# A change to a kernel

A Trainium2 kernel in raw Bass. Each change is traced through the code before it is run; then its result is given, and at the end why.

## The inputs

From the reference program:

~~~python
kernel_name = 'mk_decoder_preln_d1_seqx_r8_e9bd60'
~~~

The reference program's inputs, by name, type and shape:

~~~text
x: float32 [16, 56, 512]
ctx_4096: float32 [16, 1500, 512]
L0_attn_wq: float32 [512, 512]
L0_attn_wk: float32 [512, 128]
L0_attn_wv: float32 [512, 128]
L0_attn_wo: float32 [512, 512]
L0_xattn_Wq_d: float32 [512, 64]
L0_xattn_W_qk: float32 [64, 512]
L0_xattn_Wkv_d: float32 [512, 32]
L0_xattn_Wv_u: float32 [32, 512]
L0_ffn_gate: float32 [8, 16]
L0_ffn_kernel: float32 [512, 512]
L0_ffn_bias: float32 [512]
L0_ffn_lora_A: float32 [16, 32, 512]
L0_ffn_lora_B: float32 [16, 512, 32]
L0_ffn_lora_A_shared: float32 [32, 512]
L0_ffn_lora_B_shared: float32 [512, 32]
~~~

## The kernel

This version passes the check below. Parts that the changes do not touch are left out, as marked.

~~~python
from contextlib import ExitStack
import concourse.bass as bass
from concourse import mybir
F32 = mybir.dt.float32
F32R = mybir.dt.float32r
ALU = mybir.AluOpType
ACT = mybir.ActivationFunctionType
AX = mybir.AxisListType
B, S, D = 16, 56, 512
PAIRS = B // 2
SLOT = 64
CH = D // 128
G, R, HD = 8, 4, 16
H, L = 16, 32
LQ = D // 8
NK = 1500
KT = NK // 4
KC = 125
KG = KT // KC
HN = H * S
HALF = HN // 2
ROWT = HN // 128
KP = NK // 3
PIECES = ROWT * 3
RANK, NL = 32, 16
EPS = 1e-5
NEG = -1e30
PR = 8
STB = 3
GROUPS = 2 * KG
ADDS = 4 * KG - 1
LOOP_BODIES = 2
FIRST_LOOPED, LAST_LOOPED = 1, 6
IDENT_MADE, MASKS_MADE, PADS_MADE, ALL_MADE = 2, 6, 12, 14
PIECES_IN = [3, 3, 3, 3, 0, 0, 0, 3, 3, 0, 3, 0]
STEPS = [
    [("L0", "n"), ("N0", "n"), ("A", "a"), ("M", 2), ("T1", "n"), ("M", 1)],
    [("CT", "a"), ("K", "n"), ("M", 2)],
    [("Q1", "n"), ("M", 3)],
    [("S0", "n"), ("M", 1), ("S1", "n"), ("S2", "n"), ("S3", "n")],
    [("MT", "m"), ("SE0", "n"), ("A", "b"), ("SE1", "n"), ("SN0", "n")],
    [("CT", "b"), ("SN1", "n")],
    [("V", "n"), ("P0", "n"), ("P1", "n"), ("M", 1), ("P2", "n"), ("P3", "n"), ("XC", "f"), ("M", 2)],
    [("O1", "n"), ("M", 1), ("Y", "f"), ("M", 2)],
    [("DN", "f"), ("M", 1), ("W1", "n"), ("M", 1), ("DT", "f"), ("N1", "n")],
    [("T2", "n"), ("YT", "f"), ("CQ", "n"), ("M", 2)],
    [("N2", "f"), ("H0", "n"), ("M", 1), ("T3", "f"), ("H1", "n"), ("M", 1), ("F1", "f")],
    [("MT", "o"), ("H2", "n"), ("H3", "n"), ("F2", "f")],
]
BANK = {"A": (0, 1), "T1": 0, "CT": (0, 1), "K": 0, "Q1": 1, "S0": 0, "S1": 1, "S2": 0, "S3": 1, "MT": 1,
        "V": 1, "P0": 0, "P1": 1, "P2": 0, "P3": 1, "O1": 0, "Y": 1, "W1": 0, "DN": 1, "DT": 1, "YT": 1,
        "T2": 0, "CQ": 0, "T3": 0, "H0": 1, "H1": 1, "F1": 0, "F2": 0, "H2": 0, "H3": 1}
def steps_of(i, g):
    done = sum(PIECES_IN[g // GROUPS * GROUPS:g + 1])
    done += sum(w for h in range(g // GROUPS * GROUPS, g) for name, w in STEPS[h] if name == "M")
    for name, w in STEPS[g]:
        if name == "M":
            if 2 * i + g // GROUPS < B:
                yield name, range(done, done + w)
            done += w
            continue
        n = {"n": i + 1, "f": i - 1, "a": 2 * i + 1, "b": 2 * i + 2, "m": 2 * i, "o": 2 * i + 1}[w]
        if 0 <= n < (PAIRS if w in "nf" else B):
            yield name, n
def pieces_within(g):
    done = sum(PIECES_IN[g // GROUPS * GROUPS:g])
    done += sum(w for h in range(g // GROUPS * GROUPS, g) for name, w in STEPS[h] if name == "M")
    return range(done, done + PIECES_IN[g])
def decoder_layer(nc, x, ctx_t, wq, wk, wv, wo, wq_d, w_qk, wkv_d, wv_u, gate_t, kern, bias,
                  lora_a, lora_b, lora_as, lora_bs, out):
    with ExitStack() as stack:
        rates = {}
        def sb(name, shape, dt=F32):
            return stack.enter_context(nc.sbuf_tensor(name, shape, dt))
        def bank(name):
            return stack.enter_context(nc.psum_tensor(name, [128, 512], F32))
        def sem(name, per_pair):
            s = stack.enter_context(nc.semaphore(name))
            rates[s.name] = per_pair * LOOP_BODIES
            return s
        ctx_sb = sb("ctx_sb", [128, 2, CH, NK])
        wq_sb = sb("wq_sb", [128, CH, D])
        wk_sb = sb("wk_sb", [128, CH, 128])
        wv_sb = sb("wv_sb", [128, CH, 128])
        wo_sb = sb("wo_sb", [128, R, D])
        wqd_sb = sb("wqd_sb", [128, CH, LQ])
        wkv_sb = sb("wkv_sb", [128, CH, L])
        wqk_sb = sb("wqk_sb", [96, H, 3, L])
        wvu_sb = sb("wvu_sb", [128, D])
        kern_sb = sb("kern_sb", [128, CH, D])
# ... lines 91 to 95 left out
        p_ring = sb("p_ring", [KC, PR, HALF])
        acc = sb("acc", [KC, 2, H, 128])
# ... lines 98 to 105 left out
        xnt = sb("xnt", [128, CH, 128])
        qt = sb("qt", [128, R, 128])
# ... lines 108 to 131 left out
        g8 = sb("g8", [128, PAIRS])
        gkron = sb("gkron", [128, PAIRS, 8])
        spare = ctx_sb[:, 1, :, :].rearrange("p c k -> p (c k)")
        lora_raw = [spare[:, 0:2048], spare[:, 2048:4096]]
# ... lines 136 to 141 left out
        a_eff = nc.dram_tensor("a_eff", [PAIRS, D, RANK], F32).ap()
        b_eff = nc.dram_tensor("b_eff", [PAIRS, RANK, D], F32).ap()
        x_in = [sem(f"x_in{n}", 16) for n in range(2)]
        ctx_in = [sem(f"ctx_in{n}", 16) for n in range(2)]
        ab_in = sem("ab_in", 32)
        for s in x_in + ctx_in:
            rates[s.name] = 32
        w_attn = sem("w_attn", 0)
        w_cross = sem("w_cross", 0)
        w_ffn = sem("w_ffn", 0)
        raw_in = sem("raw_in", 0)
        eff_out = sem("eff_out", 0)
        cst_in = [sem(f"cst_in{n}", 0) for n in range(4)]
        for s in cst_in:
            rates[s.name] = 16 * 12
        m_in = [sem(f"m_in{n}", 32) for n in range(2)]
        y_out = sem("y_out", 32)
        pool_c = sem("pool_c", 0)
        dve_c = sem("dve_c", 0)
# ... lines 161 to 167 left out
        exp_done = sem("exp_done", 48)
        pv_done = sem("pv_done", 12)
        ox_sb = sem("ox_sb", 4)
        acc_done = sem("acc_done", 4 * ADDS)
        mx_done = sem("mx_done", 2 * PIECES)
        red_done = sem("red_done", 2 * PIECES)
        nm_step = sem("nm_step", 2 * 3)
        ps = {}
        for name in BANK:
            ps[name] = sem("ps_" + name, 2 if name in ("A", "CT", "MT") else 1)
        t1_sb = sem("t1_sb", 1)
        k_sb = sem("k_sb", 2)
        v_sb = sem("v_sb", 4)
        q1_sb = sem("q1_sb", 1)
        s1_sb = sem("s1_sb", 4)
        soft = sem("soft", 4)
# ... lines 184 to 186 left out
        o1_sb = sem("o1_sb", 1)
# ... lines 188 to 191 left out
        a_f = sem("a_f", 2)
# ... lines 193 to 202 left out
        def step_bank(name, n):
            b = BANK[name]
            return mi_ps[b[n % 2] if isinstance(b, tuple) else b]
        def lora_bank(q):
            return [*st_ps, *mx_ps, pv_ps][q % 6]
        block = stack.enter_context(nc.Block())
        def counter(at):
            def due(s, count):
                assert count > 0
                return count if at[0] is None else at[0] * rates[s.name] + count
            return due
        def run_bodies(eng, at, body):
            body(0)
            with eng.Fori(0, (LAST_LOOPED - FIRST_LOOPED + 1) // LOOP_BODIES) as rnd:
                at[0] = rnd
                for i in range(FIRST_LOOPED, FIRST_LOOPED + LOOP_BODIES):
                    body(i)
                at[0] = None
            for i in range(LAST_LOOPED + 1, PAIRS + 1):
                body(i)
        @block.sync
        def _(sp):
# ... lines 225 to 227 left out
            def pair_index(n):
                return n if at[0] is None else at[0] * LOOP_BODIES + n
            def batch_index(b):
                return b if at[0] is None else at[0] * (2 * LOOP_BODIES) + b
            def load_x(n):
                if n >= 2:
                    sp.wait_ge(ln[1], due(ln[1], 4 * (n - 2) + 1))
                for h in range(2):
                    dma(x_sb[h * SLOT:h * SLOT + S, n % 2, :], x[pair_index(n), h]).then_inc(x_in[n % 2], 16)
            def load_ctx(b):
                if b >= 2:
                    sp.wait_ge(ps["A"], due(ps["A"], b - 1))
                dma(ctx_sb[:, b % 2, :, :],
                    ctx_t[batch_index(b)].rearrange("(p c) k -> p c k", c=CH)).then_inc(ctx_in[b % 2], 16)
            def load_ab(n):
                dma(a_sb[:, :, 0:RANK],
                    a_eff[pair_index(n)].rearrange("(c p) r -> p c r", p=128)).then_inc(ab_in, 16)
                dma(b_sb[0:RANK, :], b_eff[pair_index(n)]).then_inc(ab_in, 16)
            def spread_ct(b):
                for part, dst in ((0, 0), (1, L), (0, 2 * L)):
                    if dst == 0:
                        sp.wait_ge(a_hi, due(a_hi, b + 1))
                    if dst == L:
                        sp.wait_ge(a_lo, due(a_lo, b + 1))
                    for t in range(4):
                        dma(c_st[dst:dst + L, b % 4, t * KT:(t + 1) * KT].bitcast(F32),
                            ct_hl[t * L:(t + 1) * L, part, :].bitcast(F32)).then_inc(cst_in[b % 4], 16)
            def spread_m(b):
                sp.wait_ge(mt_sb, due(mt_sb, b + 1))
                for part in range(2):
                    dma(q_st[96 + part:97 + part, b // 2 % 2, b % 2, :].bitcast(F32)
                        .rearrange("a (j p) -> a j p", p=128),
                        m_t[part * ROWT:(part + 1) * ROWT, :]).then_inc(m_in[b % 2], 16)
            def store_y(n):
                sp.wait_ge(f2_sb, due(f2_sb, n + 1))
                for h in range(2):
                    dma(out[pair_index(n), h], x3n[h * SLOT:h * SLOT + S, :]).then_inc(y_out, 16)
            sp.wait_ge(dve_c, due(dve_c, 1))
            load_x(0)
            for c in range(2):
                dma(wq_sb[:, 2 * c:2 * c + 2, :], wq[c * 256:(c + 1) * 256, :].rearrange("(c p) n -> p c n", p=128))\
                    .then_inc(w_attn, 16)
            dma(wk_sb[:, :, :], wk.rearrange("(c p) n -> p c n", p=128)).then_inc(w_attn, 16)
            dma(wv_sb[:, :, :], wv.rearrange("(c p) n -> p c n", p=128)).then_inc(w_attn, 16)
            dma(wkv_sb[:, :, :], wkv_d.rearrange("(p c) n -> p c n", c=CH)).then_inc(w_cross, 16)
            load_ctx(0)
            dma(wo_sb[:, :, :], wo.rearrange("(r p) n -> p r n", p=128)).then_inc(w_attn, 16)
            dma(wqd_sb[:, :, :], wq_d.rearrange("(c p) n -> p c n", p=128)).then_inc(w_cross, 16)
            for k in range(3):
                dma(wqk_sb[0:LQ, :, k, :], w_qk.rearrange("p (h l) -> p h l", l=L)).then_inc(w_cross, 16)
            for t in range(4):
                dma(wvu_sb[t * L:(t + 1) * L, :], wv_u).then_inc(w_cross, 16)
            for k in range(2):
                dma(lora_raw[k], (lora_a, lora_b)[k].rearrange("n (e f) r -> (n e) (f r)", e=8)).then_inc(raw_in, 16)
            dma(g8[:, :], gate_t).then_inc(raw_in, 16)
            spread_ct(0)
            sp.wait_ge(lora_ps, due(lora_ps, 8))
            load_ctx(1)
            dma(kern_sb[:, :, :], kern.rearrange("(c p) n -> p c n", p=128)).then_inc(w_ffn, 16)
            sp.wait_ge(pool_c, due(pool_c, PADS_MADE))
            dma(a_sb[:, :, RANK:2 * RANK], lora_as.rearrange("(c p) r -> p c r", p=128)).then_inc(w_ffn, 16)
            dma(b_sb[RANK:2 * RANK, :], lora_bs).then_inc(w_ffn, 16)
            dma(b_sb[2 * RANK:2 * RANK + 1, :], bias).then_inc(y_out, 16)
            sp.wait_ge(eff_out, due(eff_out, 32))
            def body(i):
                if 2 * i + 2 < B:
                    load_x(i + 1)
                    load_ctx(2 * i + 2)
                for g in range(2 * GROUPS):
                    for name, n in steps_of(i, g):
                        if name == "A":
                            spread_ct(n)
                            if n % 2 and n + 2 < B:
                                load_ctx(n + 2)
                        elif name == "MT":
                            spread_m(n)
                        elif name == "Y":
                            load_ab(n)
                        elif name == "F2":
                            store_y(n)
            run_bodies(sp, at, body)
            sp.wait_ge(y_out, due(y_out, 32 * PAIRS + 16))
        @block.tensor
        def _(pe):
            at = [None]
            due = counter(at)
            mm = pe.matmul
            def four_transposes(bank_, src):
                for c in range(4):
                    last = pe.transpose(bank_[:, c * 128:(c + 1) * 128], src[:, c * 128:(c + 1) * 128], ident[:, :])
                return last
            def step(name, n, i=0, g=0):
                if name == "M":
                    for p in n:
                        maxima(2 * i + g // GROUPS, p)
                if name not in BANK:
                    return
                o = step_bank(name, n)
# ... lines 326 to 332 left out
                        last = mm(o[:, 0:128], wk_sb[:, c, :], xnt[:, c, :], start=(c == 0), stop=(c == CH - 1))
                elif name == "V":
                    if n:
                        pe.wait_ge(mt_sb, due(mt_sb, 2 * n - 1))
                    for c in range(CH):
                        last = mm(o[:, 0:128], xnt[:, c, :], wv_sb[:, c, :], start=(c == 0), stop=(c == CH - 1))
                elif name == "Q1":
                    if n:
                        pe.wait_ge(ct_sb, due(ct_sb, 2 * n))
                    for r in range(R):
                        for c in range(CH):
                            last = mm(o[:, r * 128:(r + 1) * 128], wq_sb[:, c, r * 128:(r + 1) * 128],
                                      xnt[:, c, :], start=(c == 0), stop=(c == CH - 1))
                elif name in ("S0", "S1", "S2", "S3"):
                    r = int(name[1])
                    if r == 0:
                        pe.wait_ge(q1_sb, due(q1_sb, n + 1))
                        pe.wait_ge(k_sb, due(k_sb, 2 * n + 2))
                    if r >= 2:
                        pe.wait_ge(s1_sb, due(s1_sb, 4 * n + r - 1))
# ... lines 353 to 366 left out
                elif name == "O1":
                    pe.wait_ge(pt_sb, due(pt_sb, 4 * n + 4))
                    for b in range(2):
                        for g in range(G // 2):
                            last = mm(o[g * 32:(g + 1) * 32, b * 256:(b + 1) * 256], vhat[:, b, g, :],
                                      p1t[:, g, :, b * SLOT:(b + 1) * SLOT], start=True, stop=True)
                elif name == "W1":
                    pe.wait_ge(o1_sb, due(o1_sb, n + 1))
                    for r in range(R):
                        last = mm(o[:, :], qt[:, r, :], wo_sb[:, r, :], start=(r == 0), stop=(r == R - 1))
                elif name == "T2":
                    pe.wait_ge(ln[1], due(ln[1], 4 * n + 4))
                    last = four_transposes(o, xn)
                elif name == "CQ":
                    pe.wait_ge(t2_sb, due(t2_sb, n + 1))
                    for c in range(CH):
# ... lines 383 to 395 left out
                    if k == 3 and n == 0:
                        pe.wait_ge(qh_lo, due(qh_lo, 2))
                    for h in range(4):
                        head = 4 * k + h
                        last = mm(o[0:96, h * 2 * S:(h + 1) * 2 * S], wqk_sb[:, head, :, :].rearrange("p k l -> p (k l)"),
                                  cqt[:, :].rearrange("p (b s) -> p b s", b=2)[:, :, 0:S], start=True, stop=True)
                elif name == "A":
                    if n % 2:
                        pe.wait_ge(qh_lo, due(qh_lo, 2 * n + 2))
                    elif n:
                        pe.wait_ge(s1_sb, due(s1_sb, 2 * n + 3))
                    pe.wait_ge(ctx_in[slot], due(ctx_in[slot], 16 * (n // 2 + 1)))
                    for c in range(CH):
                        for t in range(4):
                            last = mm(o[t * L:(t + 1) * L, 0:KT], wkv_sb[:, c, :],
                                      ctx_sb[:, slot, c, t * KT:(t + 1) * KT], start=(c == 0), stop=(c == CH - 1))
                elif name == "CT":
                    pe.wait_ge(a_f, due(a_f, n + 1))
                    for k in range(KG):
                        last = pe.transpose(o[0:KC, k * 128:(k + 1) * 128], ct_f[:, k * KC:(k + 1) * KC], ident[:, :])
                elif name == "MT":
                    if n % 2 == 0 and n + 2 < B:
# ... lines 418 to 425 left out
                elif name == "Y":
                    if n >= PAIRS - 2:
                        pe.wait_ge(mt_sb, due(mt_sb, B - PAIRS + 1 + n))
                    pe.wait_ge(ox_sb, due(ox_sb, 4 * n + 4))
                    for h in range(H):
# ... lines 431 to 433 left out
                elif name == "DN":
                    pe.wait_ge(yu_sb, due(yu_sb, n + 1))
                    pe.wait_ge(acc_done, due(acc_done, 4 * ADDS * (n + 1)))
                    for t in range(4):
                        last = mm(o[t * L:(t + 1) * L, :], ones[0:KC, :], acc[:, slot, t:H:4, :], start=True, stop=True)
# ... lines 439 to 452 left out
                elif name == "F1":
                    pe.wait_ge(t3_sb, due(t3_sb, n + 1))
                    pe.wait_ge(ab_in, due(ab_in, 32 * (n + 1)))
                    for c in range(CH):
                        last = mm(o[0:2 * RANK, 0:128], a_sb[:, c, :], xnt[:, c, :],
                                  start=(c == 0), stop=(c == CH - 1))
                elif name == "F2":
                    if n + 2 < PAIRS:
                        pe.wait_ge(qh_lo, due(qh_lo, 4 * n + 11))
                    pe.wait_ge(f1_sb, due(f1_sb, n + 1))
                    for c in range(CH):
                        mm(o[:, :], xnt[:, c, :], kern_sb[:, c, :], start=(c == 0), stop=False)
                    last = mm(o[:, :], ax_t[:, :], b_sb[:, :], start=False, stop=True)
                last.then_inc(ps[name], 1)
            def scores(b, g, t):
                unit = b * 24 + g * 4 + t
                half, k = g // KG, g % KG
                if g == 0 and t == 0:
                    pe.wait_ge(m_in[b % 2], due(m_in[b % 2], 32 * (b // 2 + 1)))
                if unit >= STB:
                    pe.wait_ge(exp_done, due(exp_done, unit - STB + 1))
                mm(st_ps[unit % STB][0:KC, 0:HALF], c_st[:, b % 4, t * KT + k * KC:t * KT + (k + 1) * KC],
                   q_st[:, b // 2 % 2, b % 2, half * HALF:(half + 1) * HALF],
                   start=True, stop=True).then_inc(st_done, 1)
            def sums(b, g):
                half, k = g // KG, g % KG
                pe.wait_ge(exp_done, due(exp_done, b * 24 + g * 4 + 4))
                if g == 0:
                    pe.wait_ge(ct_sb, due(ct_sb, b + 1))
                if k == 0 and b * 2 + half:
                    pe.wait_ge(ox_sb, due(ox_sb, b * 2 + half))
                for t in range(4):
                    unit = b * 24 + g * 4 + t
                    last = mm(pv_ps[t * L:(t + 1) * L, 0:HALF], c_nat[:, b % 4, k, t * L:(t + 1) * L],
                              p_ring[:, unit % PR, :], start=(k == 0), stop=(k == KG - 1))
                last.then_inc(pv_done, 1)
            def maxima(b, p):
                j, k = p // 3, p % 3
                if p == 0:
                    pe.wait_ge(cst_in[b % 4], due(cst_in[b % 4], 16 * 12 * (b // 4 + 1)))
                if k == 0:
                    pe.wait_ge(qh_lo, due(qh_lo, 4 * (b // 2) + ((j + 1) * 128 - 1) // (4 * S) + 1))
                if b * PIECES + p >= 2:
                    pe.wait_ge(red_done, due(red_done, b * PIECES + p - 1))
                mm(mx_ps[(b * PIECES + p) % 2][:, 0:KP], q_st[0:96, b // 2 % 2, b % 2, j * 128:(j + 1) * 128],
                   c_st[0:96, b % 4, k * KP:(k + 1) * KP], start=True, stop=True).then_inc(mx_done, 1)
            def lora_factors():
                pe.wait_ge(raw_in, due(raw_in, 16 * 3))
                pe.wait_ge(dve_c, due(dve_c, 4))
                for q in range(8):
                    if q >= 6:
                        pe.wait_ge(lora_sb, due(lora_sb, q - 5))
                    mm(lora_bank(q)[0:64, :], gkron[:, :, :].rearrange("p i e -> p (i e)"),
                       lora_raw[q // 4][:, q % 4 * 512:(q % 4 + 1) * 512], start=True, stop=True)\
                        .then_inc(lora_ps, 1)
            pe.wait_ge(pool_c, due(pool_c, IDENT_MADE))
            step("T1", 0)
            pe.wait_ge(w_attn, due(w_attn, 16 * 5))
            step("K", 0)
            step("Q1", 0)
            pe.wait_ge(w_cross, due(w_cross, 16 * 9))
            pe.wait_ge(dve_c, due(dve_c, 3))
            pe.wait_ge(pool_c, due(pool_c, PADS_MADE))
            pe.wait_ge(k_sb, due(k_sb, 2))
            step("A", 0)
            pe.wait_ge(a_f, due(a_f, 1))
            for name in ("S0", "S1", "S2", "S3"):
                step(name, 0)
            pe.wait_ge(s1_sb, due(s1_sb, 4))
            step("V", 0)
            step("CT", 0)
            lora_factors()
            for name in ("P0", "P1", "P2", "P3", "O1", "W1", "T2", "CQ", "H0", "H1", "H2", "H3"):
                step(name, 0)
            pe.wait_ge(w_ffn, due(w_ffn, 16 * 3))
            pe.wait_ge(y_out, due(y_out, 16))
            pe.wait_ge(lora_sb, due(lora_sb, 8))
            pe.wait_ge(pool_c, due(pool_c, ALL_MADE))
            def body(i):
                for g in range(2 * GROUPS):
                    part, gg = g // GROUPS, g % GROUPS
                    bs, bm = 2 * i - 1 + part, 2 * i + part
                    todo = pieces_within(g) if bm < B else []
                    bl, gl = (bs, gg - 1) if gg else (bs - 1, GROUPS - 1)
                    for t in range(4):
                        if 0 <= bs < B:
                            scores(bs, gg, t)
                        for p in todo[t:t + 1]:
                            maxima(bm, p)
                        if t == 1 and 0 <= bl < B:
                            sums(bl, gl)
                    for name, n in steps_of(i, g):
                        step(name, n, i, g)
            run_bodies(pe, at, body)
        @block.scalar
        def _(act):
            at = [None]
            due = counter(at)
            def copy(dst, src, scale=1.0):
                return act.activation(dst, src, ACT.Copy, scale=scale)
            def step(name, n, i=0, g=0):
# ... lines 554 to 614 left out
                elif name == "T3":
                    copy(xnt[:, :, :].rearrange("p c s -> p (c s)"), o[:, :]).then_inc(t3_sb, 1)
                elif name == "F1":
                    copy(ax_t[0:2 * RANK, :], o[0:2 * RANK, 0:128]).then_inc(f1_sb, 1)
            def exponentials(b, g):
                half = g // KG
                for t in range(4):
                    unit = b * 24 + g * 4 + t
                    act.wait_ge(st_done, due(st_done, unit + 1))
                    old = unit - PR
                    if old >= 0:
                        act.wait_ge(pv_done, due(pv_done, old // 4 + 1))
                        act.wait_ge(acc_done, due(acc_done, old // 12 * ADDS + max(old % 12, 1)))
                    act.activation(p_ring[:, unit % PR, :], st_ps[unit % STB][0:KC, 0:HALF], ACT.Exp,
                                   scale=float(L) ** -0.5).then_inc(exp_done, 1)
            def out_of_sums(b, half):
                act.wait_ge(pv_done, due(pv_done, b * 6 + half * KG + KG))
                if b % 2 == 0 and half == 0 and b:
                    act.wait_ge(ps["Y"], due(ps["Y"], b // 2))
                copy(ox[:, half * 8:half * 8 + 8, b % 2, :],
                     pv_ps[:, 0:HALF].rearrange("p (h s) -> p h s", h=8)).then_inc(ox_sb, 1)
            act.wait_ge(dve_c, due(dve_c, 2))
            for name in ("T1", "Q1", "A", "V", "CT", "SE0", "SE1"):
                step(name, 0)
            for q in range(8):
                act.wait_ge(lora_ps, due(lora_ps, q + 1))
                copy(lora_eff[q // 4][:, q % 4 * 512:(q % 4 + 1) * 512], lora_bank(q)[0:64, :]).then_inc(lora_sb, 1)
            act.wait_ge(lora_sb, due(lora_sb, 8))
            for k, dst in enumerate((a_eff, b_eff)):
                act.dma_start(dst.rearrange("i (e f) r -> (i e) (f r)", e=8), lora_eff[k][:, 0:2048])\
                    .then_inc(eff_out, 16)
            for name in ("P0", "P1", "P2", "P3", "O1", "T2", "CQ", "H0", "H1", "H2", "H3"):
                step(name, 0)
            act.wait_ge(eff_out, due(eff_out, 32))
            def body(i):
                for g in range(2 * GROUPS):
                    part, gg = g // GROUPS, g % GROUPS
                    bs = 2 * i - 1 + part
                    if 0 <= bs < B:
                        exponentials(bs, gg)
                    bl, gl = (bs, gg - 1) if gg else (bs - 1, GROUPS - 1)
                    if 0 <= bl < B and gl % KG == KG - 1:
                        out_of_sums(bl, gl // KG)
                    for name, n in steps_of(i, g):
                        step(name, n, i, g)
            run_bodies(act, at, body)
        @block.vector
        def _(ve):
            at = [None]
            due = counter(at)
            def statistics(which, n, src):
                s = ln[which]
                k = (3 * n, 4 * n + 1, 5 * n + 2)[which]
                ve.bn_stats(stats[:, which, 0:6], src).then_inc(s, 1)
                ve.wait_ge(s, due(s, k + 1))
                ve.tensor_copy(stats[:, which, 6:7], eps_col[:, :])
                ve.bn_aggr(mv[:, which, :], stats[:, which, 0:6]).then_inc(s, 1)
            def normalise(which, n, src, dst):
                ve.wait_ge(ln_pow[which], due(ln_pow[which], n + 1))
                ve.tensor_scalar(dst, src, mv[:, which, 0:1], rstd[:, which, 1:2], ALU.subtract, ALU.mult)\
                    .then_inc(ln[which], 1)
            def step(name, n, i=0, g=0):
# ... lines 677 to 681 left out
                if name == "L0":
                    ve.wait_ge(x_in[slot], due(x_in[slot], 32 * (n // 2 + 1)))
                    statistics(0, n, x_sb[:, slot, :])
                elif name == "N0":
                    normalise(0, n, x_sb[:, slot, :], xn[:, :])
                elif name == "N1":
                    normalise(1, n, x2_sb[:, slot, :], xn[:, :])
                elif name == "N2":
                    normalise(2, n, x3[:, :], x3n[:, :])
                elif name in ("SN0", "SN1"):
                    softmax_end(n, int(name[2]))
                if name not in BANK:
                    return
                o = step_bank(name, n)
                if name in ("K", "S0", "S1", "S2", "S3", "W1", "H0", "H1", "H2", "H3", "DT", "YT", "F2"):
                    ve.wait_ge(ps[name], due(ps[name], n + 1))
                if name == "K":
                    for b in range(2):
                        k = o[:, b * SLOT:b * SLOT + S].unsqueeze(1).to_broadcast([128, G, S])
                        ve.tensor_tensor(khat[:, b, :, :], k, gmask[:, :].unsqueeze(2).to_broadcast([128, G, S]),
                                         ALU.mult).then_inc(k_sb, 1)
                elif name in ("S0", "S1", "S2", "S3"):
                    r = int(name[1])
                    ve.tensor_tensor(p1[:, r * G:(r + 1) * G, 0:S], o[:, 0:G * S].rearrange("p (g k) -> p g k", g=G),
                                     cmask[:, :].unsqueeze(1).to_broadcast([128, G, S]), ALU.add)\
                        .then_inc(s1_sb, 1)
                    if r % 2:
                        softmax(n, r // 2)
                elif name == "W1":
                    if n >= 2:
                        ve.wait_ge(x3_base, due(x3_base, n - 1))
                    ve.tensor_tensor(x2_sb[:, slot, :], o[:, :], x_sb[:, slot, :], ALU.add).then_inc(ln[1], 1)
                    ve.wait_ge(ln[1], due(ln[1], 4 * n + 1))
                    statistics(1, n, x2_sb[:, slot, :])
                elif name[0] == "H":
                    k = int(name[1])
                    ve.wait_ge(qh_hi, due(qh_hi, 4 * n + k + 1))
                    for b in range(2):
                        q = q_st[64:96, slot, b, k * 4 * S:(k + 1) * 4 * S].rearrange("p (h s) -> p h s", h=4)
                        last = ve.tensor_tensor(q, o[64:96, 0:448].rearrange("p (h b s) -> p b h s", b=2, s=S)[:, b],
                                                q.bitcast(F32), ALU.subtract)
                    last.then_inc(qh_lo, 1)
                elif name == "A":
                    if n:
                        ve.wait_ge(cst_in[(n - 1) % 4], due(cst_in[(n - 1) % 4], 16 * 12 * ((n - 1) // 4 + 1)))
                    ve.wait_ge(a_f, due(a_f, n + 1))
                    ve.tensor_copy(ct_hl[:, 0, :], ct_f[:, :]).then_inc(a_hi, 1)
                    ve.wait_ge(a_hi, due(a_hi, n + 1))
# ... lines 730 to 733 left out
                elif name == "YT":
# ... lines 735 to 739 left out
                    ve.wait_ge(x3_base, due(x3_base, n + 1))
                    ve.tensor_tensor(x3[:, :], x3n[:, :], x3[:, :], ALU.add).then_inc(ln[2], 1)
                    ve.wait_ge(ln[2], due(ln[2], 5 * n + 2))
                    statistics(2, n, x3[:, :])
                elif name == "F2":
                    ve.tensor_tensor(x3n[:, :], o[:, :], x3[:, :], ALU.add).then_inc(f2_sb, 1)
            def softmax(n, k):
                rows = p1[:, k * 2 * G:(k + 1) * 2 * G, 0:S]
                most = sm[:, 0, k * 2 * G:(k + 1) * 2 * G]
                ve.wait_ge(s1_sb, due(s1_sb, 4 * n + 2 * k + 2))
                ve.tensor_reduce(most, rows, AX.X, ALU.max).then_inc(soft, 1)
                ve.wait_ge(soft, due(soft, 4 * n + 2 * k + 1))
                ve.tensor_tensor(rows, rows, most.unsqueeze(2).to_broadcast([128, 2 * G, S]), ALU.subtract)\
                    .then_inc(soft, 1)
            def softmax_end(n, k):
                rows = p1[:, k * 2 * G:(k + 1) * 2 * G, 0:S]
                total, inverse = (sm[:, j, k * 2 * G:(k + 1) * 2 * G] for j in (1, 2))
                ve.wait_ge(soft_e, due(soft_e, 2 * n + k + 1))
                ve.tensor_reduce(total, rows, AX.X, ALU.add).then_inc(soft_n, 1)
                ve.wait_ge(soft_n, due(soft_n, 6 * n + 3 * k + 1))
                ve.reciprocal(inverse, total).then_inc(soft_n, 1)
                ve.wait_ge(soft_n, due(soft_n, 6 * n + 3 * k + 2))
                ve.tensor_tensor(rows, rows, inverse.unsqueeze(2).to_broadcast([128, 2 * G, S]), ALU.mult)\
                    .then_inc(soft_n, 1)
            def reduce_piece(b, p):
                unit = b * PIECES + p
                ve.wait_ge(mx_done, due(mx_done, unit + 1))
                ve.tensor_reduce(mx_p[:, p:p + 1], mx_ps[unit % 2][:, 0:KP], AX.X, ALU.max).then_inc(red_done, 1)
                if p == PIECES - 1:
                    negated_maxima(b)
            def negated_maxima(b):
                ve.wait_ge(red_done, due(red_done, (b + 1) * PIECES))
                ve.tensor_reduce(nm[:, :], mx_p[:, :].rearrange("p (j k) -> p j k", k=3), AX.X, ALU.max, negate=True)\
                    .then_inc(nm_step, 1)
                ve.wait_ge(nm_step, due(nm_step, 3 * b + 1))
                if b:
                    ve.wait_ge(ps["MT"], due(ps["MT"], b))
                ve.tensor_copy(nm_hl[:, 0, :], nm[:, :]).then_inc(nm_step, 1)
                ve.wait_ge(nm_step, due(nm_step, 3 * b + 2))
                ve.tensor_tensor(nm_hl[:, 1, :], nm[:, :], nm_hl[:, 0, :].bitcast(F32), ALU.subtract)\
                    .then_inc(nm_step, 1)
            ve.memset(x_sb[:, :, :], 0.0).then_inc(dve_c, 1)
            ve.memset(vhat[:, :, :, :], 0.0)
            ve.memset(eps_col[:, :], EPS)
            ve.memset(minus_half[:, :], -0.5).then_inc(dve_c, 1)
            step("L0", 0)
            step("N0", 0)
            ve.wait_ge(pool_c, due(pool_c, IDENT_MADE))
            ve.tensor_reduce(gmask[:, :], ident[:, :].rearrange("p (g d) -> p g d", d=HD), AX.X, ALU.add)
            ve.tensor_reduce(e8[:, :], ident[:, :].rearrange("p (a e) -> p e a", e=8), AX.X, ALU.add)\
                .then_inc(dve_c, 1)
            ve.wait_ge(dve_c, due(dve_c, 3))
            step("K", 0)
            step("A", 0)
            ve.wait_ge(pool_c, due(pool_c, MASKS_MADE))
            for name in ("S0", "S1", "S2", "S3"):
                step(name, 0)
            ve.wait_ge(raw_in, due(raw_in, 16 * 3))
            ve.tensor_tensor(gkron[:, :, :], g8[:, :].unsqueeze(2).to_broadcast([128, PAIRS, 8]),
                             e8[:, :].unsqueeze(1).to_broadcast([128, PAIRS, 8]), ALU.mult).then_inc(dve_c, 1)
            step("SN0", 0)
            step("SN1", 0)
            for name in ("W1", "N1", "H0", "H1", "H2", "H3"):
                step(name, 0)
            def body(i):
                for g in range(2 * GROUPS):
                    part, gg = g // GROUPS, g % GROUPS
                    bm = 2 * i + part
                    if bm < B:
                        for p in pieces_within(g):
                            reduce_piece(bm, p)
                    for name, n in steps_of(i, g):
                        step(name, n, i, g)
            run_bodies(ve, at, body)
        @block.gpsimd
        def _(po):
            at = [None]
            due = counter(at)
            def add_up(b, half, since=1, until=ADDS):
                if 0 <= b < B:
                    base = (b * 2 + half) * ADDS
                    dst = acc[:, b // 2 % 2, half * 8:(half + 1) * 8, b % 2 * SLOT:b % 2 * SLOT + S]
                for k in range(since, until + 1):
                    if 0 <= b < B:
                        unit = (b * 2 + half) * 12 + k
                        po.wait_ge(exp_done, due(exp_done, unit + 1))
                        if k == 1:
                            first = p_ring[:, (unit - 1) % PR, :].rearrange("p (h s) -> p h s", s=S)
                        else:
                            po.wait_ge(acc_done, due(acc_done, base + k - 1))
                            first = dst
                        po.tensor_tensor(dst, first, p_ring[:, unit % PR, :].rearrange("p (h s) -> p h s", s=S), ALU.add).then_inc(acc_done, 1)
            def power(which, n):
                if not 0 <= n < PAIRS:
                    return
                po.wait_ge(ln[which], due(ln[which], (3 * n + 2, 4 * n + 3, 5 * n + 4)[which]))
                po.tensor_tensor(rstd[:, which, 0:1], mv[:, which, 1:2], eps_col[:, :], ALU.add)\
                    .then_inc(ln_eps[which], 1)
                po.wait_ge(ln_eps[which], due(ln_eps[which], n + 1))
                po.tensor_tensor(rstd[:, which, 1:2], rstd[:, which, 0:1], minus_half[:, :], ALU.pow)\
                    .then_inc(ln_pow[which], 1)
            made = [0]
            def make(instruction):
                made[0] += 1
                instruction.then_inc(pool_c, 1)
                po.wait_ge(pool_c, due(pool_c, made[0]))
            make(po.memset(ident[:, :], 0.0))
            make(po.affine_select(out=ident[:, :], in_=ident[:, :], compare_op=ALU.not_equal, fill=1.0,
                                  base=0, pattern=[[-1, 128]], channel_multiplier=1))
            assert made[0] == IDENT_MADE
            po.wait_ge(dve_c, due(dve_c, 2))
            power(0, 0)
            make(po.memset(cmask[:, :], 0.0))
# ... lines 853 to 860 left out
            make(po.memset(cqt[64:96, :], 0.0))
            make(po.memset(wqk_sb[64:96, :, :, :], 0.0))
            make(po.memset(ax_t[64:96, :], 1.0))
            make(po.memset(b_sb[64:96, :], 0.0))
            assert made[0] == PADS_MADE
            make(po.memset(c_st[96:98, :, :].bitcast(F32), 1.0))
            po.wait_ge(eff_out, due(eff_out, 32))
            make(po.memset(acc[:, :, :, :], 1.0))
            assert made[0] == ALL_MADE
            power(1, 0)
            def body(i):
                power(0, i + 1)
                for half in range(2):
                    add_up(2 * i - 1, half)
                add_up(2 * i, 0)
                power(1, i + 1)
                add_up(2 * i, 1, until=3)
                power(2, i - 1)
                add_up(2 * i, 1, since=4)
            run_bodies(po, at, body)
def kernel(**inputs):
# ... lines 882 to 906 left out
    for name, value in arrays.items():
        value = np.ascontiguousarray(value)
        feed[f"in_{name}"] = value
        ins[name] = nc.dram_tensor(f"in_{name}", value.shape, mybir.dt.from_np(value.dtype), kind="ExternalInput").ap()
    out = nc.dram_tensor("out_y", (PAIRS, 2, S, D), F32, kind="ExternalOutput").ap()
# ... lines 912 to 915 left out
~~~

## The check

Each version is built for the chip and then run in the instruction-level simulator with its race detector on. The run must end, and the outputs must be finite and agree with the reference within bounds. A version can fail by a data race, a semaphore race, a deadlock, NaN or inf, wrong values, a read of memory that it has not written, or a refusal by the build. The simulator fills memory that was never written with NaN and refuses most reads of bytes that still belong to an earlier tile. The race detector takes semaphore waits and drains, with what follows from them, as order. Queue order serves between TensorE's matmuls and transposes, except in the row-tile case below; on another engine it does not order a compute instruction's write after an earlier compute instruction's read, whatever the distance. It also counts as data races, when nothing orders them, two engines on one PSUM bank and 32-partition quadrant, reads included; two matmuls from different row tiles of one tiling mode into one bank and quadrant; and two Pool instructions in which different Q7 cores both read or both write the same 16 partitions, the cores being counted from each operand's start partition. A wait on an engine's compute instruction covers its earlier compute instructions. Most reads of SBUF or PSUM bytes last written under another tensor's name are refused, padding included.

## Change 1, to the kernel above

~~~diff
--- before.py
+++ after.py
@@ -34,20 +34,21 @@
 IDENT_MADE, MASKS_MADE, PADS_MADE, ALL_MADE = 2, 6, 12, 14
 PIECES_IN = [3, 3, 3, 3, 0, 0, 0, 3, 3, 0, 3, 0]
 STEPS = [
-    [("L0", "n"), ("N0", "n"), ("A", "a"), ("M", 2), ("T1", "n"), ("M", 1)],
-    [("CT", "a"), ("K", "n"), ("M", 2)],
-    [("Q1", "n"), ("M", 3)],
-    [("S0", "n"), ("M", 1), ("S1", "n"), ("S2", "n"), ("S3", "n")],
-    [("MT", "m"), ("SE0", "n"), ("A", "b"), ("SE1", "n"), ("SN0", "n")],
+    [("Ah", "a"), ("M", 1), ("A", "a"), ("M", 1), ("L0", "n"), ("N0", "n")],
+    [("CT", "a"), ("T1", "n"), ("M", 2)],
+    [("K", "n"), ("M", 1), ("Qh", "n"), ("M", 1), ("Q1", "n"), ("M", 2)],
+    [("S0", "n"), ("M", 1), ("S1", "n"), ("S2", "n"), ("S3", "n"), ("SM0", "n"), ("SM1", "n")],
+    [("MT", "m"), ("SE0", "n"), ("Ah", "b"), ("A", "b"), ("SE1", "n"), ("SN0", "n")],
     [("CT", "b"), ("SN1", "n")],
-    [("V", "n"), ("P0", "n"), ("P1", "n"), ("M", 1), ("P2", "n"), ("P3", "n"), ("XC", "f"), ("M", 2)],
-    [("O1", "n"), ("M", 1), ("Y", "f"), ("M", 2)],
-    [("DN", "f"), ("M", 1), ("W1", "n"), ("M", 1), ("DT", "f"), ("N1", "n")],
-    [("T2", "n"), ("YT", "f"), ("CQ", "n"), ("M", 2)],
-    [("N2", "f"), ("H0", "n"), ("M", 1), ("T3", "f"), ("H1", "n"), ("M", 1), ("F1", "f")],
-    [("MT", "o"), ("H2", "n"), ("H3", "n"), ("F2", "f")],
+    [("V", "n"), ("P0", "n"), ("M", 1), ("P1", "n"), ("P2", "n"), ("P3", "n"), ("XC", "f"), ("M", 2)],
+    [("O1", "n"), ("M", 1), ("Y", "f"), ("M", 1)],
+    [("DN", "f"), ("M", 1), ("Wh", "n"), ("M", 2), ("W1", "n"), ("M", 1), ("DT", "f"), ("N1", "n")],
+    [("YT", "f"), ("T2", "n"), ("CQ", "n"), ("M", 1)],
+    [("N2", "f"), ("H0", "n"), ("M", 1), ("T3", "f"), ("H1", "n"), ("F1", "f"), ("M", 1), ("H2", "n")],
+    [("MT", "o"), ("H3", "n"), ("Fh", "f"), ("F2", "f")],
 ]
-BANK = {"A": (0, 1), "T1": 0, "CT": (0, 1), "K": 0, "Q1": 1, "S0": 0, "S1": 1, "S2": 0, "S3": 1, "MT": 1,
+BANK = {"Ah": (0, 1), "A": (0, 1), "Qh": 1, "Wh": 0, "Fh": 0, "T1": 0, "CT": (0, 1), "K": 0,
+        "Q1": 1, "S0": 0, "S1": 1, "S2": 0, "S3": 1, "MT": 1,
         "V": 1, "P0": 0, "P1": 1, "P2": 0, "P3": 1, "O1": 0, "Y": 1, "W1": 0, "DN": 1, "DT": 1, "YT": 1,
         "T2": 0, "CQ": 0, "T3": 0, "H0": 1, "H1": 1, "F1": 0, "F2": 0, "H2": 0, "H3": 1}
 def steps_of(i, g):
@@ -174,6 +175,8 @@
         nm_step = sem("nm_step", 2 * 3)
         ps = {}
         for name in BANK:
+            if name[-1] == "h":
+                continue
             ps[name] = sem("ps_" + name, 2 if name in ("A", "CT", "MT") else 1)
         t1_sb = sem("t1_sb", 1)
         k_sb = sem("k_sb", 2)
@@ -270,6 +273,9 @@
             dma(wk_sb[:, :, :], wk.rearrange("(c p) n -> p c n", p=128)).then_inc(w_attn, 16)
             dma(wv_sb[:, :, :], wv.rearrange("(c p) n -> p c n", p=128)).then_inc(w_attn, 16)
             dma(wkv_sb[:, :, :], wkv_d.rearrange("(p c) n -> p c n", c=CH)).then_inc(w_cross, 16)
+            for k in range(2):
+                dma(lora_raw[k], (lora_a, lora_b)[k].rearrange("n (e f) r -> (n e) (f r)", e=8)).then_inc(raw_in, 16)
+            dma(g8[:, :], gate_t).then_inc(raw_in, 16)
             load_ctx(0)
             dma(wo_sb[:, :, :], wo.rearrange("(r p) n -> p r n", p=128)).then_inc(w_attn, 16)
             dma(wqd_sb[:, :, :], wq_d.rearrange("(c p) n -> p c n", p=128)).then_inc(w_cross, 16)
@@ -277,9 +283,6 @@
                 dma(wqk_sb[0:LQ, :, k, :], w_qk.rearrange("p (h l) -> p h l", l=L)).then_inc(w_cross, 16)
             for t in range(4):
                 dma(wvu_sb[t * L:(t + 1) * L, :], wv_u).then_inc(w_cross, 16)
-            for k in range(2):
-                dma(lora_raw[k], (lora_a, lora_b)[k].rearrange("n (e f) r -> (n e) (f r)", e=8)).then_inc(raw_in, 16)
-            dma(g8[:, :], gate_t).then_inc(raw_in, 16)
             spread_ct(0)
             sp.wait_ge(lora_ps, due(lora_ps, 8))
             load_ctx(1)
@@ -316,6 +319,18 @@
                 for c in range(4):
                     last = pe.transpose(bank_[:, c * 128:(c + 1) * 128], src[:, c * 128:(c + 1) * 128], ident[:, :])
                 return last
+            def queries(o, heads):
+                for r in heads:
+                    for c in range(CH):
+                        last = mm(o[:, r * 128:(r + 1) * 128], wq_sb[:, c, r * 128:(r + 1) * 128],
+                                  xnt[:, c, :], start=(c == 0), stop=(c == CH - 1))
+                return last
+            def latents(o, slot, chunks):
+                for c in chunks:
+                    for t in range(4):
+                        last = mm(o[t * L:(t + 1) * L, 0:KT], wkv_sb[:, c, :],
+                                  ctx_sb[:, slot, c, t * KT:(t + 1) * KT], start=(c == 0), stop=(c == CH - 1))
+                return last
             def step(name, n, i=0, g=0):
                 if name == "M":
                     for p in n:
@@ -336,13 +351,13 @@
                         pe.wait_ge(mt_sb, due(mt_sb, 2 * n - 1))
                     for c in range(CH):
                         last = mm(o[:, 0:128], xnt[:, c, :], wv_sb[:, c, :], start=(c == 0), stop=(c == CH - 1))
-                elif name == "Q1":
+                elif name == "Qh":
                     if n:
                         pe.wait_ge(ct_sb, due(ct_sb, 2 * n))
-                    for r in range(R):
-                        for c in range(CH):
-                            last = mm(o[:, r * 128:(r + 1) * 128], wq_sb[:, c, r * 128:(r + 1) * 128],
-                                      xnt[:, c, :], start=(c == 0), stop=(c == CH - 1))
+                    queries(o, (0, 1))
+                    return
+                elif name == "Q1":
+                    last = queries(o, (2, 3))
                 elif name in ("S0", "S1", "S2", "S3"):
                     r = int(name[1])
                     if r == 0:
@@ -370,10 +385,14 @@
                         for g in range(G // 2):
                             last = mm(o[g * 32:(g + 1) * 32, b * 256:(b + 1) * 256], vhat[:, b, g, :],
                                       p1t[:, g, :, b * SLOT:(b + 1) * SLOT], start=True, stop=True)
+                elif name == "Wh":
+                    pe.wait_ge(o1_sb, due(o1_sb, n + 1))
+                    for r in range(R // 2):
+                        mm(o[:, :], qt[:, r, :], wo_sb[:, r, :], start=(r == 0), stop=False)
+                    return
                 elif name == "W1":
-                    pe.wait_ge(o1_sb, due(o1_sb, n + 1))
-                    for r in range(R):
-                        last = mm(o[:, :], qt[:, r, :], wo_sb[:, r, :], start=(r == 0), stop=(r == R - 1))
+                    for r in range(R // 2, R):
+                        last = mm(o[:, :], qt[:, r, :], wo_sb[:, r, :], start=False, stop=(r == R - 1))
                 elif name == "T2":
                     pe.wait_ge(ln[1], due(ln[1], 4 * n + 4))
                     last = four_transposes(o, xn)
@@ -399,16 +418,16 @@
                         head = 4 * k + h
                         last = mm(o[0:96, h * 2 * S:(h + 1) * 2 * S], wqk_sb[:, head, :, :].rearrange("p k l -> p (k l)"),
                                   cqt[:, :].rearrange("p (b s) -> p b s", b=2)[:, :, 0:S], start=True, stop=True)
-                elif name == "A":
+                elif name == "Ah":
                     if n % 2:
                         pe.wait_ge(qh_lo, due(qh_lo, 2 * n + 2))
                     elif n:
                         pe.wait_ge(s1_sb, due(s1_sb, 2 * n + 3))
                     pe.wait_ge(ctx_in[slot], due(ctx_in[slot], 16 * (n // 2 + 1)))
-                    for c in range(CH):
-                        for t in range(4):
-                            last = mm(o[t * L:(t + 1) * L, 0:KT], wkv_sb[:, c, :],
-                                      ctx_sb[:, slot, c, t * KT:(t + 1) * KT], start=(c == 0), stop=(c == CH - 1))
+                    latents(o, slot, (0, 1))
+                    return
+                elif name == "A":
+                    last = latents(o, slot, (2, 3))
                 elif name == "CT":
                     pe.wait_ge(a_f, due(a_f, n + 1))
                     for k in range(KG):
@@ -456,12 +475,16 @@
                     for c in range(CH):
                         last = mm(o[0:2 * RANK, 0:128], a_sb[:, c, :], xnt[:, c, :],
                                   start=(c == 0), stop=(c == CH - 1))
-                elif name == "F2":
+                elif name == "Fh":
                     if n + 2 < PAIRS:
                         pe.wait_ge(qh_lo, due(qh_lo, 4 * n + 11))
                     pe.wait_ge(f1_sb, due(f1_sb, n + 1))
-                    for c in range(CH):
+                    for c in range(CH // 2):
                         mm(o[:, :], xnt[:, c, :], kern_sb[:, c, :], start=(c == 0), stop=False)
+                    return
+                elif name == "F2":
+                    for c in range(CH // 2, CH):
+                        mm(o[:, :], xnt[:, c, :], kern_sb[:, c, :], start=False, stop=False)
                     last = mm(o[:, :], ax_t[:, :], b_sb[:, :], start=False, stop=True)
                 last.then_inc(ps[name], 1)
             def scores(b, g, t):
@@ -507,22 +530,25 @@
                         .then_inc(lora_ps, 1)
             pe.wait_ge(pool_c, due(pool_c, IDENT_MADE))
             step("T1", 0)
-            pe.wait_ge(w_attn, due(w_attn, 16 * 5))
-            step("K", 0)
-            step("Q1", 0)
-            pe.wait_ge(w_cross, due(w_cross, 16 * 9))
-            pe.wait_ge(dve_c, due(dve_c, 3))
-            pe.wait_ge(pool_c, due(pool_c, PADS_MADE))
-            pe.wait_ge(k_sb, due(k_sb, 2))
-            step("A", 0)
-            pe.wait_ge(a_f, due(a_f, 1))
-            for name in ("S0", "S1", "S2", "S3"):
+            pe.wait_ge(w_attn, due(w_attn, 16 * 4))
+            for name in ("K", "Qh", "Q1", "S0", "S1", "S2", "S3"):
                 step(name, 0)
             pe.wait_ge(s1_sb, due(s1_sb, 4))
             step("V", 0)
+            lora_factors()
+            pe.wait_ge(w_cross, due(w_cross, 16))
+            step("Ah", 0)
+            step("A", 0)
             step("CT", 0)
-            lora_factors()
-            for name in ("P0", "P1", "P2", "P3", "O1", "W1", "T2", "CQ", "H0", "H1", "H2", "H3"):
+            for name in ("P0", "P1", "P2", "P3", "O1"):
+                step(name, 0)
+            pe.wait_ge(w_attn, due(w_attn, 16 * 5))
+            step("Wh", 0)
+            step("W1", 0)
+            step("T2", 0)
+            pe.wait_ge(w_cross, due(w_cross, 16 * 9))
+            pe.wait_ge(pool_c, due(pool_c, PADS_MADE))
+            for name in ("CQ", "H0", "H1", "H2", "H3"):
                 step(name, 0)
             pe.wait_ge(w_ffn, due(w_ffn, 16 * 3))
             pe.wait_ge(y_out, due(y_out, 16))
@@ -634,7 +660,7 @@
                 copy(ox[:, half * 8:half * 8 + 8, b % 2, :],
                      pv_ps[:, 0:HALF].rearrange("p (h s) -> p h s", h=8)).then_inc(ox_sb, 1)
             act.wait_ge(dve_c, due(dve_c, 2))
-            for name in ("T1", "Q1", "A", "V", "CT", "SE0", "SE1"):
+            for name in ("T1", "Q1", "V"):
                 step(name, 0)
             for q in range(8):
                 act.wait_ge(lora_ps, due(lora_ps, q + 1))
@@ -643,7 +669,7 @@
             for k, dst in enumerate((a_eff, b_eff)):
                 act.dma_start(dst.rearrange("i (e f) r -> (i e) (f r)", e=8), lora_eff[k][:, 0:2048])\
                     .then_inc(eff_out, 16)
-            for name in ("P0", "P1", "P2", "P3", "O1", "T2", "CQ", "H0", "H1", "H2", "H3"):
+            for name in ("SE0", "SE1", "A", "CT", "P0", "P1", "P2", "P3", "O1", "T2", "CQ", "H0", "H1", "H2", "H3"):
                 step(name, 0)
             act.wait_ge(eff_out, due(eff_out, 32))
             def body(i):
@@ -688,6 +714,8 @@
                     normalise(1, n, x2_sb[:, slot, :], xn[:, :])
                 elif name == "N2":
                     normalise(2, n, x3[:, :], x3n[:, :])
+                elif name in ("SM0", "SM1"):
+                    softmax(n, int(name[2]))
                 elif name in ("SN0", "SN1"):
                     softmax_end(n, int(name[2]))
                 if name not in BANK:
@@ -705,8 +733,6 @@
                     ve.tensor_tensor(p1[:, r * G:(r + 1) * G, 0:S], o[:, 0:G * S].rearrange("p (g k) -> p g k", g=G),
                                      cmask[:, :].unsqueeze(1).to_broadcast([128, G, S]), ALU.add)\
                         .then_inc(s1_sb, 1)
-                    if r % 2:
-                        softmax(n, r // 2)
                 elif name == "W1":
                     if n >= 2:
                         ve.wait_ge(x3_base, due(x3_base, n - 1))
@@ -761,6 +787,21 @@
                 ve.wait_ge(soft_n, due(soft_n, 6 * n + 3 * k + 2))
                 ve.tensor_tensor(rows, rows, inverse.unsqueeze(2).to_broadcast([128, 2 * G, S]), ALU.mult)\
                     .then_inc(soft_n, 1)
+            def add_up_last():
+                b = B - 1
+                ve.wait_ge(acc_done, due(acc_done, 2 * b * ADDS))
+                for half in range(2):
+                    dst = acc[:, b // 2 % 2, half * 8:(half + 1) * 8, b % 2 * SLOT:b % 2 * SLOT + S]
+                    for k in range(1, ADDS + 1):
+                        unit = (b * 2 + half) * 12 + k
+                        ve.wait_ge(exp_done, due(exp_done, unit + 1))
+                        if k == 1:
+                            first = p_ring[:, (unit - 1) % PR, :].rearrange("p (h s) -> p h s", s=S)
+                        else:
+                            ve.wait_ge(acc_done, due(acc_done, (b * 2 + half) * ADDS + k - 1))
+                            first = dst
+                        ve.tensor_tensor(dst, first, p_ring[:, unit % PR, :].rearrange("p (h s) -> p h s", s=S),
+                                         ALU.add).then_inc(acc_done, 1)
             def reduce_piece(b, p):
                 unit = b * PIECES + p
                 ve.wait_ge(mx_done, due(mx_done, unit + 1))
@@ -790,18 +831,19 @@
                 .then_inc(dve_c, 1)
             ve.wait_ge(dve_c, due(dve_c, 3))
             step("K", 0)
-            step("A", 0)
             ve.wait_ge(pool_c, due(pool_c, MASKS_MADE))
             for name in ("S0", "S1", "S2", "S3"):
                 step(name, 0)
             ve.wait_ge(raw_in, due(raw_in, 16 * 3))
             ve.tensor_tensor(gkron[:, :, :], g8[:, :].unsqueeze(2).to_broadcast([128, PAIRS, 8]),
                              e8[:, :].unsqueeze(1).to_broadcast([128, PAIRS, 8]), ALU.mult).then_inc(dve_c, 1)
-            step("SN0", 0)
-            step("SN1", 0)
+            for name in ("SM0", "SM1", "SN0", "SN1", "A"):
+                step(name, 0)
             for name in ("W1", "N1", "H0", "H1", "H2", "H3"):
                 step(name, 0)
             def body(i):
+                if i == PAIRS:
+                    add_up_last()
                 for g in range(2 * GROUPS):
                     part, gg = g // GROUPS, g % GROUPS
                     bm = 2 * i + part
@@ -864,14 +906,15 @@
             make(po.memset(b_sb[64:96, :], 0.0))
             assert made[0] == PADS_MADE
             make(po.memset(c_st[96:98, :, :].bitcast(F32), 1.0))
+            power(1, 0)
             po.wait_ge(eff_out, due(eff_out, 32))
             make(po.memset(acc[:, :, :, :], 1.0))
             assert made[0] == ALL_MADE
-            power(1, 0)
             def body(i):
                 power(0, i + 1)
-                for half in range(2):
-                    add_up(2 * i - 1, half)
+                if i < PAIRS:
+                    for half in range(2):
+                        add_up(2 * i - 1, half)
                 add_up(2 * i, 0)
                 power(1, i + 1)
                 add_up(2 * i, 1, until=3)
~~~

### Trace

1. The diff in order.
 - `STEPS`: new half steps Ah, Qh, Wh, Fh and new SM0/SM1; L0, T1, K, YT, F1 and H2 move, and the M counts change.
 - `BANK`/`ps`: the half steps get banks but no semaphore.
 - SP: the `lora_raw` and `g8` loads (`raw_in`) move ahead of `load_ctx(0)`.
 - PE: Q1, W1, A and F2 are split in two.
 - PE prologue: new order; the `w_attn` wait drops to 64 and is later raised to 80; a `w_cross` wait of 16 appears, with 144 later; the `dve_c` 3 and `k_sb` 2 waits go; PADS_MADE moves.
 - ACT prologue: the LoRA copies come before SE, A and CT.
 - VE: softmax becomes its own step; `add_up_last` takes batch 15; A(0) moves.
 - Pool: `power(1, 0)` moves up, and batch 15 is skipped.

2. M counts. HN = 16*56 = 896, ROWT = 7, PIECES = 21. First half: PIECES_IN gives 12, M gives 1+1, 2, 1+1+2, 1 = 9, so 21. Second half: PIECES_IN gives 0+3+3+0+3+0 = 9; M gives 3, 2, 4, 1, 2 = 12, so 21. PE and VE use the same generator, and the totals match `red_done`.

3. Split accumulations. Does a half step lose its partial sum? Wh writes r = 0, 1 with `start=(r == 0), stop=False`; W1 goes on with `start=False`. Between them come only M matmuls (`mx_ps`) and score or sum matmuls (`st_ps`, `pv_ps`), which are other banks. Fh/F2 sit next to each other. Qh completes groups r = 0, 1 before Q1 starts r = 2, 3; a later `start` clears bits and leaves data, as the Trainium skill's PSUM page states. Ah starts four quadrants, each cleared separately, and A continues chunks 2 and 3. The sums survive.

4. Half steps on other engines. VE's list for `ps[name]` names no half step, and the later branches do not match. ACT's corresponding lines are left out. `name[0] == "H"` does not match Ah, Qh, Wh or Fh. Nothing printed breaks.

5. Bank hand-over in the steady state. Ah "a" for i = 2 has n = 5, bank 1, and waits `qh_lo` 12, which is H3 of pair 2. Ah "b" has n = 6, bank 0, and waits `s1_sb` 15, which is S2 of pair 3. Qh with n = 3 waits `ct_sb` 6, so CT(5) has been read. These fences moved with the first half. T1's own fence, and YT's, lie in lines left out.

6. `add_up_last`: could VE block PE? It runs at the start of body 8 and needs exponentials of batch 15. Those come from `scores(15, gg)` in g = 0..5 of body 8. Steps in that part are "n" = 9, "a" = 17, "b" = 18, "m" = 16, all outside their limits, so PE needs nothing from VE's steps there. ACT's ring reuse needs `acc_done`, which VE itself advances one unit at a time. The "f" steps for pair 7 begin at g = 6. No cycle appears. Two engines increment `acc_done`, but VE first waits for 2*15*11 = 330, which is all of Pool's share, and Pool issues no more. For buffer reuse, `exp_done` of batch 15 follows PE scores issued after DN(5), the last reader of that `acc` slot. The hand-over is ordered.

7. Prologue dependencies. PE runs T1, K, Q, S0-S3, V, then `lora_factors`, which needs `dve_c` 4. VE makes that after S3 and `raw_in` 48, before SM0. ACT runs T1, Q1, V, eight copies, then SE0, which follows VE's SM0. VE's SN1 needs SE1; its A needs ACT's A, which follows SE1. SP blocks in `spread_ct(0)` on `a_hi`, for which PE's A needs only loads already issued. No cycle here either. The removed `k_sb` wait is repeated inside S0 by `due(k_sb, 2 * n + 2)`; PADS_MADE still precedes CQ, which the padded `cqt` and `wqk_sb` need.

8. LoRA loads. Does the earlier `raw_in` load collide with `ctx_sb` slot 1? `load_ctx(0)` fills slot 0, and `load_ctx(1)` still follows `lora_ps` 8. The bytes are disjoint in time.

9. The lowered wait: `pe.wait_ge(w_attn, due(w_attn, 16 * 4))`. SP issues two halves of `wq_sb`, `wk_sb` and `wv_sb`, then `wkv_sb`, the LoRA loads, `load_ctx(0)` and `wo_sb`; five of these increment `w_attn` by 16, total 80. Does anything hold the `wo` load until the first four have landed? Between `wv_sb` and `wo_sb` the SP code has no wait. Therefore all five are in flight with one semaphore, and 64 can be made of increments of `wo_sb` plus a part of the others. For example, 16+16+16 from wq and wk, 10 from wv and 6 from wo reach 64 with wv unfinished. The earlier value, 80, could be reached only by all five.

10. Could queue order close it? The DMA page of the Trainium skill says completion is not FIFO per issuing engine: engines finish independently, HWDGE can post part of the count at once, and two DMAs in flight that share a semaphore can satisfy a wait early. So the four loads are not proved complete when K reads `wk_sb`. The helper `dma` is in lines left out; whichever queue it names, no printed wait separates the loads.

11. The second such wait: `pe.wait_ge(w_cross, due(w_cross, 16))` before Ah. Nine loads increment `w_cross` (wkv, wqd, three wqk, four wvu), and no SP wait lies between `wkv_sb` and the rest before `spread_ct(0)`. By count alone, sixteen can be reached by `wqd_sb` and others. The same form, met later. The old 144 needed all nine.

12. Weighing. Accumulations, counts, the last batch and the prologue cycles close. The partial wait of step 9 does not: different increments can meet it. It is met very early, right after T1(0), and does not depend on the schedule as a structural fact. The unordered reads of `wk_sb` and `wq_sb` follow from it, so a data race is the nearest alternative; the ambiguous wait is the root and is reached first. The forecast is a semaphore race on `w_attn`.

Verdict before the run: it fails with a semaphore race (chance of passing: 14 in 100).

### Result

The version failed with a semaphore race.

~~~text
SemaphoreRace: PE (I-356) waits for semaphore $105 w_attn >= 64, which can be met by SP (I-55) (incremented it to 16), SP (I-56) (incremented it to 32), SP (I-57) (incremented it to 48), SP (I-58) (incremented it to 64) and also by SP (I-56) (incremented it to 32), SP (I-57) (incremented it to 48), SP (I-58) (incremented it to 64), SP (I-64) (incremented it to 80): on hardware the wait may pass after either.
~~~

## Trying a fix

Step 9 found it: SP I-64 is the `wo_sb` load, whose 80th count can replace part of I-55 in `w_attn >= 64`. Step 11's `w_cross >= 16` is also a partial wait. Each partial wait needs its own semaphore. `PADS_MADE` also slid behind P0, which likely reads padded columns of `p1`.

~~~diff
--- before.py
+++ after.py
@@ -149,4 +149,6 @@
             rates[s.name] = 32
         w_attn = sem("w_attn", 0)
+        w_out = sem("w_out", 0)
+        w_kv = sem("w_kv", 0)
         w_cross = sem("w_cross", 0)
         w_ffn = sem("w_ffn", 0)
@@ -273,10 +275,10 @@
             dma(wk_sb[:, :, :], wk.rearrange("(c p) n -> p c n", p=128)).then_inc(w_attn, 16)
             dma(wv_sb[:, :, :], wv.rearrange("(c p) n -> p c n", p=128)).then_inc(w_attn, 16)
-            dma(wkv_sb[:, :, :], wkv_d.rearrange("(p c) n -> p c n", c=CH)).then_inc(w_cross, 16)
+            dma(wkv_sb[:, :, :], wkv_d.rearrange("(p c) n -> p c n", c=CH)).then_inc(w_kv, 16)
             for k in range(2):
                 dma(lora_raw[k], (lora_a, lora_b)[k].rearrange("n (e f) r -> (n e) (f r)", e=8)).then_inc(raw_in, 16)
             dma(g8[:, :], gate_t).then_inc(raw_in, 16)
             load_ctx(0)
-            dma(wo_sb[:, :, :], wo.rearrange("(r p) n -> p r n", p=128)).then_inc(w_attn, 16)
+            dma(wo_sb[:, :, :], wo.rearrange("(r p) n -> p r n", p=128)).then_inc(w_out, 16)
             dma(wqd_sb[:, :, :], wq_d.rearrange("(c p) n -> p c n", p=128)).then_inc(w_cross, 16)
             for k in range(3):
@@ -537,16 +539,16 @@
             step("V", 0)
             lora_factors()
-            pe.wait_ge(w_cross, due(w_cross, 16))
+            pe.wait_ge(w_kv, due(w_kv, 16))
             step("Ah", 0)
             step("A", 0)
             step("CT", 0)
+            pe.wait_ge(pool_c, due(pool_c, PADS_MADE))
             for name in ("P0", "P1", "P2", "P3", "O1"):
                 step(name, 0)
-            pe.wait_ge(w_attn, due(w_attn, 16 * 5))
+            pe.wait_ge(w_out, due(w_out, 16))
             step("Wh", 0)
             step("W1", 0)
             step("T2", 0)
-            pe.wait_ge(w_cross, due(w_cross, 16 * 9))
-            pe.wait_ge(pool_c, due(pool_c, PADS_MADE))
+            pe.wait_ge(w_cross, due(w_cross, 16 * 8))
             for name in ("CQ", "H0", "H1", "H2", "H3"):
                 step(name, 0)
~~~

Now `w_attn` totals 64, `w_cross` 128, and `w_out` and `w_kv` 16 each, so every wait needs all increments of its semaphore. Both splits and the new prologue order remain. The earlier pad wait adds no cycle in printed code, because Pool reaches 12 without PE. Two more semaphores are needed. The main risk is a hidden bank hand-over: P0 now follows CT(0) without the LoRA waits between, so its left-out lines must wait for `ct_sb`. Chance of passing: 70 in 100.

The patched version passed the check.

The run confirms that the semaphore race is gone in the simulator; the patched version was not run on a chip. In the message I-64's 16 replace all of I-55's; 80 is the value that it leaves, not a single count. Own semaphores are one way and not the only one: a load that SP issues after a wait for the counted loads would also be safe. "Both splits" should be four: Ah, Qh, Wh, Fh. The `PADS_MADE` hunk guesses at left-out lines; no run tested it alone. It adds order that nothing shown requires, giving up overlap of P0 to W1 with Pool's pads; T2 follows them anyway, through `power(1, 0)` and N1. Before change 1 this wait also stood ahead of P0. No `ct_sb` fault showed.

## Why change 1 failed

In `w_attn >= 64`, the increment that the wait does not count would be safe if it were ordered after the wait or after the increments that the wait counted; the `wo_sb` load is neither. The Trainium skill's DMA page says that completion is not FIFO per issuing engine. Before the change, `16 * 5` and `16 * 9` were full totals. A chip could be harmed too, since the matmuls could read weights that have not landed.

The trace in hindsight. The forecast was right, and step 9 decided it. Step 11's second partial wait, `w_cross` at 16 out of nine loads, was never reported; the patched version removes it with `w_kv`. One step is false. Step 3: "Between them come only M matmuls (`mx_ps`) and score or sum matmuls"; Wh and W1 share one group, and `scores` and `sums` run before that group's steps, so only M matmuls come between. Steps 4 and 5 left doubts on unprinted lines; the patched version keeps those parts and clears the check. Step 7 tested the moved `PADS_MADE` wait against CQ only and did not ask about P0; no run showed a fault there. Step 10 noted the unprinted `dma` helper; the message shows SP.

To carry over. When a wait on loads asks for less than a semaphore's total, and its engine does not already know the counted loads complete, check each load that it does not count: unless that load's increment is ordered after the wait or after the increments that the wait counts, it may stand in for one of them.
